# A change to a kernel

A Trainium2 kernel in Tile for eight cores. Each change is traced through the code before it is run; then its result is given, and at the end why.

## The inputs

From the reference program:

~~~python
kernel_name = 'mk_perceiver_d1_seqx_r4_c2b384'
~~~

The reference program's inputs, by name, type and shape, before any split over the cores:

~~~text
x: bfloat16 [32, 32, 256]
ctx_1024: bfloat16 [32, 257, 256]
L0_xattn_Wq: bfloat16 [256, 256]
L0_xattn_bq: bfloat16 [256]
L0_xattn_Wk: bfloat16 [256, 256]
L0_xattn_bk: bfloat16 [256]
L0_xattn_Wv: bfloat16 [256, 256]
L0_xattn_bv: bfloat16 [256]
L0_attn_Wq: bfloat16 [256, 1024]
L0_attn_Wk: bfloat16 [256, 1024]
L0_attn_Wv: bfloat16 [256, 1024]
L0_attn_Wo: bfloat16 [1024, 256]
L0_attn_W_feat: bfloat16 [64, 128]
L0_ffn_w1: bfloat16 [1024, 256]
L0_ffn_w2: bfloat16 [256, 1024]
~~~

## The kernel

This version passes the check below.

~~~python
from concourse import bass, mybir
from concourse.masks import make_identity
from concourse.kernels.custom_comms.mesh import tile_mesh_allgather_device
ACT = mybir.ActivationFunctionType
ALU = mybir.AluOpType
AX = mybir.AxisListType
BF = mybir.dt.bfloat16
I16 = mybir.dt.int16
F32 = mybir.dt.float32
GROUPS = [list(range(8))]
def input_shard_spec():
    core = ("core_a", "core_b", "hbm")
    return {"x": (core, None, None), "ctx_1024": (core, None, None),
            "L0_ffn_w1": (core, None), "L0_ffn_w2": (None, core)}
SCHEDULE = (
    "P1 0 | q6 | q5 | P2 1 | E1 A | P0 2 | E2 D | S1 A | P3 3 | E0 A | S2 D | L1 4 5 | E3 A | S0 D | L2 6 "
    "0 | Xb1 | S3 D | L0 1 2 | Xa1 | L3 3 5 | Xa2 | Xb2 | V1 4 | Xa3 | V0 6 | VE1 D | Xb3 | Aa1 0 | Ab1 | "
    "Aa2 3 | Xa0 | Ab2 | Aa3 4 | K1 | Ab3 | K2 | q7 5 | Xb0 | K3 | N2 0 | q8 | VE0 A | N3 1 | Ya2 | Aa0 3 "
    "| GT | Ya3 | Ab0 | Yb2 | Yb3 | N1 4 | K0 | Yc3 | N0 2 | Ya1 | Yc2 | T3 | Ya0 | Yb1 | Z3 A | T2 | Yb0 "
    "| Yc1 | Z2 A | W3 | Yc0 | T1 | Z1 D | T0 | W2 | Z0 D | W1 | W0 "
)
def kernel(tc, ins, outs):
    nc = tc.nc
    x, ctx = ins["x"], ins["ctx_1024"]
    out = outs[0]
    with tc.sbuf_pool(name="w", bufs=1) as wp, tc.sbuf_pool(name="work", bufs=2) as sp, \
            tc.sbuf_pool(name="grp", bufs=4) as gp, tc.psum_pool(name="ps", bufs=1) as pp:
        def load(eng, name, shape, src):
            t = wp.tile(shape, BF, name=name)
            eng.dma_start(out=t[:], in_=src)
            return t
        def rows(ap):
            return ap.rearrange("(c p) d -> p c d", p=128)
        def small(name, n=1):
            return gp.tile([128, n], F32, name=name)
        def bank(i, shape, dt=F32):
            return pp.tile(shape, dt, name=f"b{i}")
        zero = wp.tile([128, 128], BF, name="zero")
        nc.vector.memset(zero[:], 0.0)
        xt = wp.tile([128, 256], BF, name="xt")
        wqx = wp.tile([128, 2, 256], BF, name="wqx")
        wkx = wp.tile([128, 2, 256], BF, name="wkx")
        wvx = wp.tile([128, 2, 256], BF, name="wvx")
        cx = wp.tile([128, 4, 2, 256], BF, name="cx")
        bq = wp.tile([128, 2, 1], BF, name="bq")
        w2 = wp.tile([128, 2, 128], BF, name="w2")
        ctx_pairs = [ctx[2 * h:2 * h + 2, 0:256, :].rearrange("b (p c) d -> p b (c d)", c=2) for h in range(2)]
        nc.scalar.dma_start(out=wqx[:], in_=rows(ins["L0_xattn_Wq"][:, :]))
        nc.scalar.dma_start(out=bq[:], in_=ins["L0_xattn_bq"][:].rearrange("(c p) -> p c", p=128).unsqueeze(2),
                            allow_slow_non_contiguous=True)
        nc.scalar.preload_act_table_set("natural_log_exp_and_others")
        nc.sync.dma_start(out=xt[:], in_=x[:, :, :].rearrange("b s d -> (b s) d"))
        nc.sync.dma_start(out=wkx[:], in_=rows(ins["L0_xattn_Wk"][:, :]))
        nc.sync.dma_start(out=cx[:, 0:2].rearrange("p b c d -> p b (c d)"), in_=ctx_pairs[0])
        nc.sync.dma_start(out=cx[:, 2:4].rearrange("p b c d -> p b (c d)"), in_=ctx_pairs[1])
        w1 = load(nc.sync, "w1", [128, 256], ins["L0_ffn_w1"][:, :])
        nc.sync.dma_start(out=w2[:], in_=rows(ins["L0_ffn_w2"][:, :]))
        nc.sync.dma_start(out=wvx[:], in_=rows(ins["L0_xattn_Wv"][:, :]))
        bv = load(nc.sync, "bv", [128, 256], ins["L0_xattn_bv"][:].partition_broadcast(128))
        wq = load(nc.sync, "wq", [128, 2, 1024], rows(ins["L0_attn_Wq"][:, :]))
        wk = load(nc.sync, "wk", [128, 2, 1024], rows(ins["L0_attn_Wk"][:, :]))
        wf = wp.tile([128, 128], BF, name="wf")
        for h in range(2):
            nc.sync.dma_start(out=wf[h * 64:(h + 1) * 64], in_=ins["L0_attn_W_feat"][:, :])
        idb = wp.tile([128, 128], BF, name="idb")
        make_identity(nc, idb[:])
        eps = wp.tile([128, 2], F32, name="eps")
        nc.gpsimd.memset(eps[:, 0:1], 1e-5)
        nc.gpsimd.memset(eps[:, 1:2], 65536e-5)
        cl = load(nc.gpsimd, "cl", [4, 256], ctx[:, 256, :])
        mhalf = wp.tile([128, 1], F32, name="mhalf")
        nc.gpsimd.memset(mhalf[:], -0.5)
        blk = wp.tile([128, 4], BF, name="blk")
        nc.gpsimd.memset(blk[:], 1.0)
        nc.gpsimd.affine_select(out=blk[:], in_=blk[:], compare_op=ALU.is_ge, fill=0.0, base=0,
                                pattern=[[-32, 4]], channel_multiplier=1)
        nc.gpsimd.affine_select(out=blk[:], in_=blk[:], compare_op=ALU.is_ge, fill=0.0, base=31,
                                pattern=[[32, 4]], channel_multiplier=-1)
        mask = wp.tile([128, 32], BF, name="mask")
        nc.gpsimd.memset(mask[:], 1.0)
        for b in range(4):
            r = slice(b * 32, b * 32 + 32)
            nc.gpsimd.affine_select(out=mask[r], in_=mask[r], compare_op=ALU.is_ge, fill=0.0, base=0,
                                    pattern=[[1, 32]], channel_multiplier=-1)
        nhalf = wp.tile([128, 128], BF, name="nhalf")
        nc.gpsimd.memset(nhalf[:], -0.5)
        ones = wp.tile([128, 128], F32, name="ones")
        nc.gpsimd.memset(ones[:], 1.0)
        vext = wp.tile([128, 16, 65], BF, name="vext")
        nc.gpsimd.memset(vext[:, :, 64:65], 1.0)
        xpb = wp.tile([128, 256], F32, name="xpb")
        nc.gpsimd.tensor_tensor(xpb[:], xt[:], bv[:], ALU.add)
        sums = wp.tile([128, 2], F32, name="sums")
        allsums = wp.tile([128, 8, 2], F32, name="allsums")
        wtm = wp.tile([128, 4, 128], BF, name="wtm")
        wta = wp.tile([128, 8, 4, 128], BF, name="wta")
        x1 = wp.tile([128, 256], F32, name="x1")
        x2 = wp.tile([128, 256], F32, name="x2")
        every = wp.tile([128, 8, 256], BF, name="every")
        xs2 = small("xs2")
        xc3 = wp.tile([128, 257], F32, name="xc3")
        nc.gpsimd.memset(xc3[:, 256:257], 256e-5 * 1e-5 ** 0.5)
        ac, dv = nc.scalar.copy, nc.vector.tensor_copy
        def warm(tile, n, cols=512):
            for _ in range(n):
                nc.tensor.matmul(tile[:, 0:cols], lhsT=zero[:],
                                 rhs=zero[:].unsqueeze(1).to_broadcast([128, cols // 128, 128]), start=True, stop=True)
        def transpose256(src, b, evac):
            pt = bank(b, [128, 2, 128], BF)
            for c in range(2):
                nc.tensor.transpose(pt[:, c], src[:, c * 128:(c + 1) * 128], idb[:])
            dst = sp.tile([128, 2, 128], BF, name="xnt")
            evac(dst[:], pt[:])
            return dst
        def stats(src):
            st = small("st", 6)
            nc.vector.bn_stats(st[:], src)
            mv = small("mv", 2)
            nc.vector.bn_aggr(mv[:], st[:])
            lg = small("lg")
            nc.scalar.activation(lg[:], mv[:, 1:2], ACT.Ln, bias=eps[:, 0:1])
            rs = small("rs")
            nc.scalar.activation(rs[:], lg[:], ACT.Exp, scale=-0.5)
            xc = sp.tile([128, 256], BF, name="xc")
            nc.vector.tensor_scalar(xc[:], src, mv[:, 0:1], None, ALU.subtract)
            return rs, xc
        def scaled(xc, rs):
            xn = sp.tile([128, 256], BF, name="xn")
            nc.vector.tensor_scalar(xn[:], xc[:], rs[:], None, ALU.mult)
            return xn
        ENGINES = {mybir.EngineType.PE, mybir.EngineType.Activation, mybir.EngineType.DVE}
        with tc.manual_schedule(engines=ENGINES):
            junkp = pp.tile([128, 512], F32, name="pacc")
            warm(junkp, 7)
            xn = scaled(*reversed(stats(xt[:])))
            mt = wp.tile([128, 2, 256], BF, name="mt")
            for dc in range(2):
                pm = bank(dc, [128, 256])
                for ec in range(2):
                    nc.tensor.matmul(pm[:], lhsT=wqx[:, ec, dc * 128:(dc + 1) * 128], rhs=wkx[:, ec],
                                     start=(ec == 0), stop=(ec == 1))
                ac(mt[:, dc], pm[:])
            pb = bank(6, [128, 2])
            for c in range(2):
                for ec in range(2):
                    nc.tensor.matmul(pb[:, c:c + 1], lhsT=wkx[:, ec, c * 128:(c + 1) * 128], rhs=bq[:, ec],
                                     start=(ec == 0), stop=(ec == 1))
            bqk = wp.tile([128, 2], F32, name="bqk")
            dv(bqk[:], pb[:])
            xnt = transpose256(xn, 2, dv)
            ctxt = wp.tile([128, 2, 4, 258], BF, name="ctxt")
            def ctx_t(b, i):
                pt = bank(i, [128, 2, 256], BF)
                for c in range(2):
                    for dc in range(2):
                        nc.tensor.transpose(pt[:, dc, c * 128:(c + 1) * 128], cx[:, b, c, dc * 128:(dc + 1) * 128], idb[:])
                return lambda evac: evac(ctxt[:, :, b, 0:256], pt[:])
            ctx_t(0, 3)(ac)
            ev1 = ctx_t(1, 4)
            ev1(dv)
            pq = [bank(5, [128, 128]), bank(6, [128, 128])]
            for c in (1, 0):
                for dc in range(2):
                    nc.tensor.matmul(pq[c][:], lhsT=mt[:, dc, c * 128:(c + 1) * 128], rhs=xnt[:, dc],
                                     start=(dc == 0), stop=(dc == 1))
            qkt = sp.tile([128, 2, 128], BF, name="qkt")
            nc.scalar.activation(qkt[:, 1], pq[1][:], ACT.Identity, bias=bqk[:, 1:2])
            nc.vector.tensor_scalar(qkt[:, 0], pq[0][:], bqk[:, 0:1], None, ALU.add)
            ctx_t(2, 0)(ac)
            ev3 = ctx_t(3, 1)
            pt = bank(2, [128, 2, 4], BF)
            for dc in range(2):
                nc.tensor.transpose(pt[:, dc], cl[:, dc * 128:(dc + 1) * 128], idb[0:4, 0:4])
            ev3(dv)
            dv(ctxt[:, :, :, 256], pt[:])
            ps = bank(3, [128, 257])
            for dc in range(2):
                for b in range(4):
                    nc.tensor.matmul(ps[b * 32:(b + 1) * 32], lhsT=qkt[:, dc, b * 32:(b + 1) * 32],
                                     rhs=ctxt[:, dc, b, 0:257], start=(dc == 0), stop=(dc == 1),
                                     tile_position=(0, b * 32), skip_group_check=True)
            for i, w in enumerate((w1[:], w2[:].rearrange("p a b -> p (a b)"))):
                jw = sp.tile([128, 256], BF, name="junk")
                nc.scalar.activation(jw[:], w, ACT.Abs, accum_out=sums[:, i:i + 1])
            tile_mesh_allgather_device(tc, allsums[:], sums[:], "R p f -> S p R f", replica_groups=GROUPS)
            wv = load(nc.gpsimd, "wv", [128, 2, 1024], rows(ins["L0_attn_Wv"][:, :]))
            wo = load(nc.gpsimd, "wo", [128, 8, 256], rows(ins["L0_attn_Wo"][:, :]))
            wvt = wp.tile([128, 2, 256], BF, name="wvt")
            pt = bank(4, [128, 2, 256], BF)
            for ec in range(2):
                for dc in range(2):
                    nc.tensor.transpose(pt[:, dc, ec * 128:(ec + 1) * 128], wvx[:, ec, dc * 128:(dc + 1) * 128], idb[:])
            warm(junkp, 1)
            nmx = small("nmx")
            nc.vector.reduce_max(nmx[:], ps[:], axis=AX.X, negate=True)
            pr = sp.tile([128, 257], BF, name="pr")
            zz = small("zz")
            nc.scalar.activation(pr[:], ps[:], ACT.Exp, bias=nmx[:], accum_out=zz[:])
            prm = sp.tile([128, 4], BF, name="prm")
            nc.vector.tensor_scalar(prm[:], blk[:], pr[:, 256:257], None, ALU.mult)
            rz = small("rz")
            nc.vector.reciprocal(rz[:], zz[:])
            pt2 = bank(5, [128, 3, 128], BF)
            for c in range(2):
                nc.tensor.transpose(pt2[:, c], pr[:, c * 128:(c + 1) * 128], idb[:])
            pt3 = bank(6, [128, 128], BF)
            nc.tensor.transpose(pt3[0:4], prm[:], idb[:])
            prt = sp.tile([128, 3, 128], BF, name="prt")
            dv(prt[:, 0:2], pt2[:, 0:2])
            ac(prt[0:4, 2], pt3[0:4])
            ac(wvt[:], pt[:])
            py = bank(0, [128, 2, 128])
            for dc in range(2):
                for c in range(2):
                    for b in range(4):
                        nc.tensor.matmul(py[:, dc, b * 32:(b + 1) * 32], lhsT=cx[:, b, c, dc * 128:(dc + 1) * 128],
                                         rhs=prt[:, c, b * 32:(b + 1) * 32], start=(dc == 0 and c == 0 and b == 0),
                                         stop=False, skip_group_check=True)
            for dc in range(2):
                nc.tensor.matmul(py[:, dc], lhsT=cl[:, dc * 128:(dc + 1) * 128], rhs=prt[0:4, 2], start=False,
                                 stop=(dc == 1), skip_group_check=True)
            yt = sp.tile([128, 2, 128], BF, name="yt")
            dv(yt[:], py[:])
            warm(junkp, 2)
            po = bank(1, [128, 256])
            for dc in range(2):
                nc.tensor.matmul(po[:], lhsT=yt[:, dc], rhs=wvt[:, dc], start=(dc == 0), stop=(dc == 1))
            nc.vector.scalar_tensor_tensor(x1[:], po[:], rz[:], xpb[:], ALU.mult, ALU.add)
            psum = bank(3, [128, 2, 8])
            nc.tensor.matmul(psum[:], lhsT=ones[:], rhs=allsums[:].rearrange("p r w -> p w r"), start=True, stop=True)
            warm(junkp, 5)
            tot, sw, ri, swd = (wp.tile([128, 2], F32, name=n) for n in ("tot", "sw", "ri", "swd"))
            wi = wp.tile([128, 4, 128], I16, name="wi")
            rs, xc = stats(x1[:])
            nc.vector.reduce_sum(tot[:], psum[:], axis=AX.X)
            nc.vector.tensor_scalar(sw[:], tot[:], 1.0 / 262144, 1e-5, ALU.mult, ALU.max)
            xn2 = scaled(xc, rs)
            nc.vector.reciprocal(ri[:], sw[:])
            nc.vector.tensor_scalar(swd[:], sw[:], 1.0 / 127, None, ALU.mult)
            xnt2 = transpose256(xn2, 2, dv)
            pacc_bank = pp.tile([128, 512], F32, name="pacc")
            pacc, pacc2 = pacc_bank[:, 0:256], pacc_bank[:, 256:512]
            G = [dict() for _ in range(4)]
            pvs, q, wdone = {}, {}, []
            def op_P(g, s, d):
                d["pqk"] = bank(s[0], [128, 2, 2, 128])
                for a, w in ((0, wq), (1, wk)):
                    for c in range(2):
                        cc = 2 * g + c
                        for dc in range(2):
                            nc.tensor.matmul(d["pqk"][:, a, c], lhsT=w[:, dc, cc * 128:(cc + 1) * 128],
                                             rhs=xnt2[:, dc], start=(dc == 0), stop=(dc == 1))
            def op_E(g, s, d, eng):
                d["qk"] = gp.tile([128, 2, 2, 128], BF, name="qk")
                (dv if eng == "D" else ac)(d["qk"][:], d["pqk"][:])
            def op_S(g, s, d, eng):
                d["sq"] = gp.tile([128, 2, 2, 128], BF, name="sq")
                if eng == "A":
                    nc.scalar.activation(d["sq"][:], d["qk"][:], ACT.Square)
                else:
                    (nc.vector if eng == "D" else nc.gpsimd).tensor_tensor(d["sq"][:], d["qk"][:], d["qk"][:], ALU.mult)
            def op_L(g, s, d):
                d["pl"] = [bank(i, [128, 2, 2, 128]) for i in s]
                for w, name in ((wf, "qk"), (nhalf, "sq")):
                    for p in range(2):
                        r = slice(p * 64, p * 64 + 64)
                        nc.tensor.matmul(d["pl"][p][:], lhsT=w[r], rhs=d[name][r], start=(name == "qk"),
                                         stop=(name == "sq"))
            def op_X(g, s, d, p):
                d["ft", p] = gp.tile([128, 2, 2, 128], BF, name=f"ft{p}")
                nc.scalar.activation(d["ft", p][:], d["pl"][p][:], ACT.Exp)
            def op_A(g, s, d, p):
                if s:
                    d["pa"] = bank(s[0], [128, 4, 32])
                for c in range(2):
                    for b in range(4):
                        r = slice(b * 32, b * 32 + 32)
                        nc.tensor.matmul(d["pa"][r, c * 2 + p], lhsT=d["ft", p][:, 1, c, r], rhs=d["ft", p][:, 0, c, r],
                                         start=True, stop=True, tile_position=(0, b * 32), skip_group_check=True)
            def op_K(g, s, d):
                d["am"] = gp.tile([128, 4, 32], BF, name="am")
                nc.vector.tensor_tensor(d["am"][:], d["pa"][:], mask[:].unsqueeze(1).to_broadcast([128, 4, 32]), ALU.mult)
            def op_N(g, s, d):
                pn = bank(s[0], [128, 512])
                d["pn"] = pn[:, 0:260].rearrange("p (h e) -> p h e", h=4)
                d["pt"] = pn[:, 260:388].bitcast(BF).rearrange("p (c t) -> p c t", c=2)
                for h in range(4):
                    for b in range(4):
                        r = slice(b * 32, b * 32 + 32)
                        nc.tensor.matmul(d["pn"][r, h], lhsT=d["am"][r, h], rhs=vext[r, g * 4 + h], start=True,
                                         stop=True, tile_position=(b * 32, b * 32), skip_group_check=True)
            def op_Y(g, s, d, part):
                if part == 0:
                    d["dn"] = small("dn", 4)
                    nc.vector.tensor_scalar(d["dn"][:], d["pn"][:, :, 64], 128e-6, None, ALU.add)
                elif part == 1:
                    d["rd"] = small("rd", 4)
                    nc.vector.reciprocal(d["rd"][:], d["dn"][:])
                else:
                    d["y2"] = gp.tile([128, 4, 64], BF, name="y2")
                    nc.vector.tensor_tensor(d["y2"][:], d["pn"][:, :, 0:64],
                                            d["rd"][:].unsqueeze(2).to_broadcast([128, 4, 64]), ALU.mult)
            def op_T(g, s, d):
                for c in range(2):
                    nc.tensor.transpose(d["pt"][:, c], d["y2"][:, 2 * c:2 * c + 2], idb[:])
            def op_Z(g, s, d, eng):
                d["y2t"] = gp.tile([128, 2, 128], BF, name="y2t")
                (dv if eng == "D" else ac)(d["y2t"][:], d["pt"][:])
            def op_W(g, s, d):
                for c in range(2):
                    nc.tensor.matmul(pacc[:], lhsT=d["y2t"][:, c], rhs=wo[:, g * 2 + c],
                                     start=(not wdone and c == 0), stop=(len(wdone) == 3 and c == 1))
                wdone.append(g)
            def op_V(v, s):
                pvs[v] = bank(s[0], [128, 512])
                for dc in range(2):
                    nc.tensor.matmul(pvs[v][:], lhsT=xnt2[:, dc], rhs=wv[:, dc, v * 512:(v + 1) * 512],
                                     start=(dc == 0), stop=(dc == 1))
            def op_VE(v, eng):
                (dv if eng == "D" else ac)(vext[:, v * 8:(v + 1) * 8, 0:64], pvs[v][:].rearrange("p (h e) -> p h e", h=8))
            def op_q(i, s):
                if i in (5, 6):
                    k = i - 5
                    src = w2[:].rearrange("p a b -> p (a b)") if k else w1[:]
                    nc.vector.tensor_scalar(wi[:, 2 * k:2 * k + 2].rearrange("p a b -> p (a b)"), src, ri[:, k:k + 1],
                                            None, ALU.mult)
                elif i == 7:
                    q["pt"] = bank(s[0], [128, 4, 128], BF)
                    for c in range(4):
                        nc.tensor.transpose(q["pt"][:, c], wi[:, c].bitcast(BF), idb[:])
                else:
                    nc.vector.tensor_scalar(wtm[:], q["pt"][:].bitcast(I16), -1.0, 1.0, ALU.max, ALU.min)
            for item in SCHEDULE.split("|"):
                name, *slots = item.split()
                eng = slots.pop() if slots and not slots[-1].isdigit() else None
                slots = [int(i) for i in slots]
                g = int(name[-1]) if name[-1].isdigit() else 0
                if name == "F":
                    warm(pacc2, slots[0], 256)
                elif name == "GT":
                    nc.scalar.preload_act_table(ACT.Gelu)
                elif name[0] == "q":
                    op_q(g, slots)
                elif name[:2] == "VE":
                    op_VE(g, eng)
                elif name[0] == "V":
                    op_V(g, slots)
                elif name[0] in "ESZ":
                    {"E": op_E, "S": op_S, "Z": op_Z}[name[0]](g, slots, G[g], eng)
                elif name[0] in "XAY":
                    {"X": op_X, "A": op_A, "Y": op_Y}[name[0]](g, slots, G[g], "abc".index(name[1]))
                else:
                    {"P": op_P, "L": op_L, "K": op_K, "N": op_N, "T": op_T, "W": op_W}[name[0]](g, slots, G[g])
            nc.vector.scalar_tensor_tensor(x2[:], pacc[:], 1.0, x1[:], ALU.mult, ALU.add, accum_out=xs2[:])
            tile_mesh_allgather_device(tc, wta[:].rearrange("p r a b -> p r (a b)"), wtm[:].rearrange("p a b -> p (a b)"),
                                       "R p f -> S p R f", replica_groups=GROUPS)
            junkf = bank(6, [128, 512])
            warm(junkf, 6)
            nc.vector.tensor_scalar(xc3[:, 0:256], x2[:], 256.0, xs2[:], ALU.mult, ALU.subtract)
            am1 = small("am1")
            nc.vector.tensor_reduce(am1[:], xc3[:], axis=AX.X, op=ALU.max, apply_absolute_value=True)
            junk = sp.tile([128, 256], BF, name="junk")
            ssq = small("ssq")
            nc.scalar.activation(junk[:], xc3[:, 0:256], ACT.Square, scale=1.0 / 16, accum_out=ssq[:])
            rs3 = small("rs")
            nc.gpsimd.tensor_tensor(ssq[:], ssq[:], eps[:, 1:2], ALU.add)
            nc.gpsimd.tensor_tensor(rs3[:], ssq[:], mhalf[:], ALU.pow)
            k1 = small("k1")
            nc.vector.reciprocal(k1[:], am1[:])
            ai = sp.tile([128, 2, 128], I16, name="ai")
            nc.vector.tensor_scalar(ai[:].rearrange("p a b -> p (a b)"), xc3[:, 0:256], k1[:], 127.0, ALU.mult, ALU.mult)
            pt = bank(0, [128, 2, 128], BF)
            for c in range(2):
                nc.tensor.transpose(pt[:, c], ai[:, c].bitcast(BF), idb[:])
            at = sp.tile([128, 2, 128], BF, name="at")
            nc.vector.tensor_scalar(at[:], pt[:].bitcast(I16), -128.0, 127.0, ALU.max, ALU.min)
            g1 = small("g1")
            nc.vector.tensor_scalar(g1[:], am1[:], rs3[:], swd[:, 0:1], ALU.mult, ALU.mult)
            ge = sp.tile([128, 1024], BF, name="ge")
            am2 = small("am2", 3)
            for v, (lo, hi_) in enumerate(((0, 2), (2, 5), (5, 8))):
                cols = slice(lo * 128, hi_ * 128)
                ph = bank(1 + v, [128, hi_ - lo, 128])
                for ic in range(2):
                    nc.tensor.matmul(ph[:], lhsT=at[:, ic], rhs=wta[:, lo:hi_, ic], start=(ic == 0), stop=(ic == 1))
                nc.scalar.activation(ge[:, cols], ph[:].rearrange("p a b -> p (a b)"), ACT.Gelu, scale=g1[:])
                nc.vector.tensor_reduce(am2[:, v:v + 1], ge[:, cols], axis=AX.X, op=ALU.max, apply_absolute_value=True)
                if v == 1:
                    nc.vector.scalar_tensor_tensor(am2[:, 0:1], am2[:, 0:1], 1e-5, am2[:, 1:2], ALU.max, ALU.max)
            warm(junkf, 6)
            amh = small("amh")
            nc.vector.tensor_tensor(amh[:], am2[:, 0:1], am2[:, 2:3], ALU.max)
            k2 = small("k2")
            nc.vector.reciprocal(k2[:], amh[:])
            hi = sp.tile([128, 8, 128], I16, name="hi")
            ht = sp.tile([128, 8, 128], BF, name="ht")
            po = bank(0, [128, 256])
            pts = []
            for v in range(2):
                r = slice(v * 4, v * 4 + 4)
                nc.vector.tensor_scalar(hi[:, r].rearrange("p a b -> p (a b)"), ge[:, v * 512:(v + 1) * 512], k2[:], 127.0,
                                        ALU.mult, ALU.mult)
                pt = bank(4 + v, [128, 4, 128], BF)
                for c in range(4):
                    nc.tensor.transpose(pt[:, c], hi[:, v * 4 + c].bitcast(BF), idb[:])
                pts.append(pt)
            osc = small("osc")
            nc.vector.tensor_scalar(osc[:], amh[:], swd[:, 1:2], None, ALU.mult)
            for v in range(2):
                r = slice(v * 4, v * 4 + 4)
                nc.vector.tensor_scalar(ht[:, r], pts[v][:].bitcast(I16), -128.0, 127.0, ALU.max, ALU.min)
                for ic in range(v * 4, v * 4 + 4):
                    nc.tensor.matmul(po[:], lhsT=ht[:, ic], rhs=wta[:, ic, 2:4], start=(ic == 0), stop=(ic == 7))
            fin = sp.tile([128, 256], BF, name="fin")
            nc.vector.scalar_tensor_tensor(fin[:], po[:], osc[:], x2[:], ALU.mult, ALU.add)
        pieces = [slice(b * 32, b * 32 + 32) for b in range(4)]
        with tc.collective(replica_groups=GROUPS, shared_outs=[every[:]], sems=4) as cc:
            incs = [cc.remote_dma_broadcast_einops(every[r], fin[r], remote_sem=sem, repeat="R p f -> S p R f")
                    for r, sem in zip(pieces, cc.sems)]
            for r, sem, inc in zip(pieces, cc.sems, incs):
                cc.wait_inc(sem, inc, acquire=[every[r]])
        rows_out = out[:, :, :].rearrange("(r b) s d -> b s r d", r=8)
        for b, r in enumerate(pieces):
            (nc.scalar if b % 2 else nc.sync).dma_start(out=rows_out[b], in_=every[r])
~~~

## The check

Each version is built for the chip and then run in the instruction-level simulator with its race detector on. The run must end, and the outputs must be finite and agree with the reference within bounds. A version can fail by a data race, a semaphore race, a deadlock, NaN or inf, wrong values, a read of memory that it has not written, or a refusal by the build. The simulator fills memory that was never written with NaN and refuses most reads of bytes that still belong to an earlier tile. Tile gives a tile its slot at its first write; tiles of one tag take their slots in the order in which the code first writes them, while other ready work may be reordered; a deadlock over slots is found when the kernel is built. The race detector takes semaphore waits and drains, with what follows from them, as order. Queue order serves between TensorE's matmuls and transposes, except in the row-tile case below; on another engine it does not order a compute instruction's write after an earlier compute instruction's read, whatever the distance. It also counts as data races, when nothing orders them, two engines on one PSUM bank and 32-partition quadrant, reads included; two matmuls from different row tiles of one tiling mode into one bank and quadrant; and two Pool instructions in which different Q7 cores both read or both write the same 16 partitions, the cores being counted from each operand's start partition. A wait on an engine's compute instruction covers its earlier compute instructions. Most reads of SBUF or PSUM bytes last written under another tensor's name are refused, padding included.

## Change 1, to the kernel above

~~~diff
--- before.py
+++ after.py
@@ -12,12 +12,14 @@
     core = ("core_a", "core_b", "hbm")
     return {"x": (core, None, None), "ctx_1024": (core, None, None),
             "L0_ffn_w1": (core, None), "L0_ffn_w2": (None, core)}
+UNSCALED = 3
 SCHEDULE = (
-    "P1 0 | q6 | q5 | P2 1 | E1 A | P0 2 | E2 D | S1 A | P3 3 | E0 A | S2 D | L1 4 5 | E3 A | S0 D | L2 6 "
-    "0 | Xb1 | S3 D | L0 1 2 | Xa1 | L3 3 5 | Xa2 | Xb2 | V1 4 | Xa3 | V0 6 | VE1 D | Xb3 | Aa1 0 | Ab1 | "
-    "Aa2 3 | Xa0 | Ab2 | Aa3 4 | K1 | Ab3 | K2 | q7 5 | Xb0 | K3 | N2 0 | q8 | VE0 A | N3 1 | Ya2 | Aa0 3 "
-    "| GT | Ya3 | Ab0 | Yb2 | Yb3 | N1 4 | K0 | Yc3 | N0 2 | Ya1 | Yc2 | T3 | Ya0 | Yb1 | Z3 A | T2 | Yb0 "
-    "| Yc1 | Z2 A | W3 | Yc0 | T1 | Z1 D | T0 | W2 | Z0 D | W1 | W0 "
+    "P2 0 | PW | q1 | XS | q2 | q3 | MB 1 | q4 D | P1 2 | q6 D | LR | q5 D | XR | q7 3 | P0 4 | XM | E1 D "
+    "| P3 5 | V0 6 | S1 D | E3 A | q8 | L1 1 2 | E0 D | VE0 A | S3 D | V1 5 | Xb1 | S0 D | Xa1 | L3 3 6 | "
+    "E2 D | Aa1 4 | Xa3 | Ab1 | S2 D | L0 2 1 | K1 | Xb3 | VE1 D | L2 0 3 | Xa0 | Aa3 4 | Xb0 | Ab3 | N1 "
+    "6 | K3 | Xb2 | Aa0 5 | Ya1 | Ab0 | Yb1 | N3 2 | K0 | Xa2 | Ya3 | Yc1 | N0 1 | GT | Aa2 4 | Ya0 | Ab2 "
+    "| Yb3 | Yb0 | T1 | K2 | Yc0 | N2 3 | Yc3 | T0 | Z1 A | Ya2 | T3 | Yb2 | Z0 A | W1 | Yc2 | Z3 A | W0 "
+    "| T2 | W3 | Z2 D | W2 "
 )
 def kernel(tc, ins, outs):
     nc = tc.nc
@@ -53,10 +55,10 @@
         nc.sync.dma_start(out=wkx[:], in_=rows(ins["L0_xattn_Wk"][:, :]))
         nc.sync.dma_start(out=cx[:, 0:2].rearrange("p b c d -> p b (c d)"), in_=ctx_pairs[0])
         nc.sync.dma_start(out=cx[:, 2:4].rearrange("p b c d -> p b (c d)"), in_=ctx_pairs[1])
+        bv = load(nc.sync, "bv", [128, 256], ins["L0_xattn_bv"][:].partition_broadcast(128))
         w1 = load(nc.sync, "w1", [128, 256], ins["L0_ffn_w1"][:, :])
         nc.sync.dma_start(out=w2[:], in_=rows(ins["L0_ffn_w2"][:, :]))
         nc.sync.dma_start(out=wvx[:], in_=rows(ins["L0_xattn_Wv"][:, :]))
-        bv = load(nc.sync, "bv", [128, 256], ins["L0_xattn_bv"][:].partition_broadcast(128))
         wq = load(nc.sync, "wq", [128, 2, 1024], rows(ins["L0_attn_Wq"][:, :]))
         wk = load(nc.sync, "wk", [128, 2, 1024], rows(ins["L0_attn_Wk"][:, :]))
         wf = wp.tile([128, 128], BF, name="wf")
@@ -64,9 +66,8 @@
             nc.sync.dma_start(out=wf[h * 64:(h + 1) * 64], in_=ins["L0_attn_W_feat"][:, :])
         idb = wp.tile([128, 128], BF, name="idb")
         make_identity(nc, idb[:])
-        eps = wp.tile([128, 2], F32, name="eps")
+        eps = wp.tile([128, 1], F32, name="eps")
         nc.gpsimd.memset(eps[:, 0:1], 1e-5)
-        nc.gpsimd.memset(eps[:, 1:2], 65536e-5)
         cl = load(nc.gpsimd, "cl", [4, 256], ctx[:, 256, :])
         mhalf = wp.tile([128, 1], F32, name="mhalf")
         nc.gpsimd.memset(mhalf[:], -0.5)
@@ -88,18 +89,28 @@
         nc.gpsimd.memset(ones[:], 1.0)
         vext = wp.tile([128, 16, 65], BF, name="vext")
         nc.gpsimd.memset(vext[:, :, 64:65], 1.0)
+        cmat = wp.tile([128, 2, 256], BF, name="cmat")
+        nc.gpsimd.memset(cmat[:], -1.0 / 256)
+        nc.gpsimd.affine_select(out=cmat[:], in_=cmat[:], compare_op=ALU.not_equal, fill=255.0 / 256, base=0,
+                                pattern=[[128, 2], [-1, 256]], channel_multiplier=1)
+        mcol = wp.tile([128, 1], BF, name="mcol")
+        nc.gpsimd.memset(mcol[:], 1.0 / 256)
         xpb = wp.tile([128, 256], F32, name="xpb")
+        xpm = wp.tile([128, 1], F32, name="xpm")
+        bvs = wp.tile([128, 1], F32, name="bvs")
+        xpc = wp.tile([128, 256], F32, name="xpc")
         nc.gpsimd.tensor_tensor(xpb[:], xt[:], bv[:], ALU.add)
         sums = wp.tile([128, 2], F32, name="sums")
         allsums = wp.tile([128, 8, 2], F32, name="allsums")
         wtm = wp.tile([128, 4, 128], BF, name="wtm")
         wta = wp.tile([128, 8, 4, 128], BF, name="wta")
-        x1 = wp.tile([128, 256], F32, name="x1")
+        x1c = wp.tile([128, 256], F32, name="x1c")
+        x1m = wp.tile([128, 1], F32, name="x1m")
+        x2m = wp.tile([128, 1], F32, name="x2m")
         x2 = wp.tile([128, 256], F32, name="x2")
         every = wp.tile([128, 8, 256], BF, name="every")
-        xs2 = small("xs2")
         xc3 = wp.tile([128, 257], F32, name="xc3")
-        nc.gpsimd.memset(xc3[:, 256:257], 256e-5 * 1e-5 ** 0.5)
+        nc.gpsimd.memset(xc3[:, 256:257], 1e-5 * 1e-5 ** 0.5)
         ac, dv = nc.scalar.copy, nc.vector.tensor_copy
         def warm(tile, n, cols=512):
             for _ in range(n):
@@ -118,12 +129,12 @@
             mv = small("mv", 2)
             nc.vector.bn_aggr(mv[:], st[:])
             lg = small("lg")
-            nc.scalar.activation(lg[:], mv[:, 1:2], ACT.Ln, bias=eps[:, 0:1])
+            nc.scalar.activation(lg[:], mv[:, 1:2], ACT.Ln, bias=eps[:])
             rs = small("rs")
             nc.scalar.activation(rs[:], lg[:], ACT.Exp, scale=-0.5)
             xc = sp.tile([128, 256], BF, name="xc")
             nc.vector.tensor_scalar(xc[:], src, mv[:, 0:1], None, ALU.subtract)
-            return rs, xc
+            return rs, xc, mv
         def scaled(xc, rs):
             xn = sp.tile([128, 256], BF, name="xn")
             nc.vector.tensor_scalar(xn[:], xc[:], rs[:], None, ALU.mult)
@@ -132,7 +143,8 @@
         with tc.manual_schedule(engines=ENGINES):
             junkp = pp.tile([128, 512], F32, name="pacc")
             warm(junkp, 7)
-            xn = scaled(*reversed(stats(xt[:])))
+            rs1, xc1, mv1 = stats(xt[:])
+            xn = scaled(xc1, rs1)
             mt = wp.tile([128, 2, 256], BF, name="mt")
             for dc in range(2):
                 pm = bank(dc, [128, 256])
@@ -148,6 +160,9 @@
             bqk = wp.tile([128, 2], F32, name="bqk")
             dv(bqk[:], pb[:])
             xnt = transpose256(xn, 2, dv)
+            nc.vector.reduce_sum(bvs[:], bv[:], axis=AX.X)
+            nc.gpsimd.tensor_scalar(xpm[:], bvs[:], 1.0 / 256, mv1[:, 0:1], ALU.mult, ALU.add)
+            nc.gpsimd.tensor_scalar(xpc[:], xpb[:], xpm[:], None, ALU.subtract)
             ctxt = wp.tile([128, 2, 4, 258], BF, name="ctxt")
             def ctx_t(b, i):
                 pt = bank(i, [128, 2, 256], BF)
@@ -184,13 +199,17 @@
                 nc.scalar.activation(jw[:], w, ACT.Abs, accum_out=sums[:, i:i + 1])
             tile_mesh_allgather_device(tc, allsums[:], sums[:], "R p f -> S p R f", replica_groups=GROUPS)
             wv = load(nc.gpsimd, "wv", [128, 2, 1024], rows(ins["L0_attn_Wv"][:, :]))
-            wo = load(nc.gpsimd, "wo", [128, 8, 256], rows(ins["L0_attn_Wo"][:, :]))
-            wvt = wp.tile([128, 2, 256], BF, name="wvt")
-            pt = bank(4, [128, 2, 256], BF)
-            for ec in range(2):
-                for dc in range(2):
-                    nc.tensor.transpose(pt[:, dc, ec * 128:(ec + 1) * 128], wvx[:, ec, dc * 128:(dc + 1) * 128], idb[:])
-            warm(junkp, 1)
+            wo = wp.tile([128, 8, 257], BF, name="wo")
+            wos = wp.tile([128, 8, 128], F32, name="wos")
+            nc.gpsimd.dma_start(out=wo[:, :, 0:256], in_=rows(ins["L0_attn_Wo"][:, :]))
+            wvt = wp.tile([128, 2, 257], BF, name="wvt")
+            pt = bank(4, [128, 2, 256])
+            ptm = bank(2, [128, 2])
+            for dc in range(2):
+                for ec in range(2):
+                    lhsT = wvx[:, ec, dc * 128:(dc + 1) * 128]
+                    nc.tensor.matmul(pt[:, dc], lhsT=lhsT, rhs=cmat[:, ec], start=(ec == 0), stop=(ec == 1))
+                    nc.tensor.matmul(ptm[:, dc:dc + 1], lhsT=lhsT, rhs=mcol[:], start=(ec == 0), stop=(ec == 1))
             nmx = small("nmx")
             nc.vector.reduce_max(nmx[:], ps[:], axis=AX.X, negate=True)
             pr = sp.tile([128, 257], BF, name="pr")
@@ -208,7 +227,8 @@
             prt = sp.tile([128, 3, 128], BF, name="prt")
             dv(prt[:, 0:2], pt2[:, 0:2])
             ac(prt[0:4, 2], pt3[0:4])
-            ac(wvt[:], pt[:])
+            ac(wvt[:, :, 0:256], pt[:])
+            ac(wvt[:, :, 256], ptm[:])
             py = bank(0, [128, 2, 128])
             for dc in range(2):
                 for c in range(2):
@@ -222,26 +242,47 @@
             yt = sp.tile([128, 2, 128], BF, name="yt")
             dv(yt[:], py[:])
             warm(junkp, 2)
-            po = bank(1, [128, 256])
+            po = bank(1, [128, 257])
             for dc in range(2):
                 nc.tensor.matmul(po[:], lhsT=yt[:, dc], rhs=wvt[:, dc], start=(dc == 0), stop=(dc == 1))
-            nc.vector.scalar_tensor_tensor(x1[:], po[:], rz[:], xpb[:], ALU.mult, ALU.add)
+            xc = sp.tile([128, 256], BF, name="xc")
+            nc.vector.scalar_tensor_tensor(xc[:], po[:, 0:256], rz[:], xpc[:], ALU.mult, ALU.add)
             psum = bank(3, [128, 2, 8])
             nc.tensor.matmul(psum[:], lhsT=ones[:], rhs=allsums[:].rearrange("p r w -> p w r"), start=True, stop=True)
-            warm(junkp, 5)
+            warm(junkp, 2)
             tot, sw, ri, swd = (wp.tile([128, 2], F32, name=n) for n in ("tot", "sw", "ri", "swd"))
             wi = wp.tile([128, 4, 128], I16, name="wi")
-            rs, xc = stats(x1[:])
-            nc.vector.reduce_sum(tot[:], psum[:], axis=AX.X)
-            nc.vector.tensor_scalar(sw[:], tot[:], 1.0 / 262144, 1e-5, ALU.mult, ALU.max)
-            xn2 = scaled(xc, rs)
-            nc.vector.reciprocal(ri[:], sw[:])
-            nc.vector.tensor_scalar(swd[:], sw[:], 1.0 / 127, None, ALU.mult)
-            xnt2 = transpose256(xn2, 2, dv)
+            xct = transpose256(xc, 2, dv)
+            x1r = wp.tile([128, 256], F32, name="x1r")
+            nc.scalar.activation(x1r[:], po[:, 0:256], ACT.Copy, scale=rz[:])
+            nc.scalar.activation(x1m[:], po[:, 256:257], ACT.Identity, scale=rz[:], bias=xpm[:])
+            nc.gpsimd.tensor_tensor(x1c[:], x1r[:], xpc[:], ALU.add)
+            xsq = sp.tile([128, 2, 128], BF, name="xsq")
+            lgt = wp.tile([128, 128], F32, name="lgt")
+            rst = wp.tile([128, 128], F32, name="rst")
+            xnt2 = wp.tile([128, 2, 128], BF, name="xnt2")
             pacc_bank = pp.tile([128, 512], F32, name="pacc")
-            pacc, pacc2 = pacc_bank[:, 0:256], pacc_bank[:, 256:512]
+            pacc, pacc2 = pacc_bank[:, 0:257], pacc_bank[:, 384:512]
             G = [dict() for _ in range(4)]
             pvs, q, wdone = {}, {}, []
+            def op_R(name, s):
+                if name == "XS":
+                    nc.vector.tensor_tensor(xsq[:], xct[:], xct[:], ALU.mult)
+                elif name == "MB":
+                    q["pm"] = bank(s[0], [128, 128])
+                    for dc in range(2):
+                        nc.tensor.matmul(q["pm"][:], lhsT=nhalf[:], rhs=xsq[:, dc], start=(dc == 0), stop=(dc == 1))
+                elif name == "LR":
+                    nc.scalar.activation(lgt[:], q["pm"][:], ACT.Ln, scale=-2.0 / 256, bias=eps[:])
+                elif name == "PW":
+                    nc.gpsimd.tensor_tensor(wos[:], wo[:, :, 0:128], wo[:, :, 128:256], ALU.add)
+                    for n in (64, 32, 16, 8, 4, 2, 1):
+                        nc.gpsimd.tensor_tensor(wos[:, :, 0:n], wos[:, :, 0:n], wos[:, :, n:2 * n], ALU.add)
+                    nc.gpsimd.tensor_scalar(wo[:, :, 256], wos[:, :, 0], 1.0 / 256, None, ALU.mult)
+                elif name == "XR":
+                    nc.scalar.activation(rst[:], lgt[:], ACT.Exp, scale=-0.5)
+                else:
+                    nc.vector.tensor_tensor(xnt2[:], xct[:], rst[:].unsqueeze(1).to_broadcast([128, 2, 128]), ALU.mult)
             def op_P(g, s, d):
                 d["pqk"] = bank(s[0], [128, 2, 2, 128])
                 for a, w in ((0, wq), (1, wk)):
@@ -249,10 +290,16 @@
                         cc = 2 * g + c
                         for dc in range(2):
                             nc.tensor.matmul(d["pqk"][:, a, c], lhsT=w[:, dc, cc * 128:(cc + 1) * 128],
-                                             rhs=xnt2[:, dc], start=(dc == 0), stop=(dc == 1))
+                                             rhs=(xct if g < UNSCALED else xnt2)[:, dc], start=(dc == 0),
+                                             stop=(dc == 1))
             def op_E(g, s, d, eng):
                 d["qk"] = gp.tile([128, 2, 2, 128], BF, name="qk")
-                (dv if eng == "D" else ac)(d["qk"][:], d["pqk"][:])
+                if g < UNSCALED:
+                    nc.vector.tensor_tensor(d["qk"][:].rearrange("p a c t -> p (a c) t"),
+                                            d["pqk"][:].rearrange("p a c t -> p (a c) t"),
+                                            rst[:].unsqueeze(1).to_broadcast([128, 4, 128]), ALU.mult)
+                else:
+                    (dv if eng == "D" else ac)(d["qk"][:], d["pqk"][:])
             def op_S(g, s, d, eng):
                 d["sq"] = gp.tile([128, 2, 2, 128], BF, name="sq")
                 if eng == "A":
@@ -318,12 +365,20 @@
                                      start=(dc == 0), stop=(dc == 1))
             def op_VE(v, eng):
                 (dv if eng == "D" else ac)(vext[:, v * 8:(v + 1) * 8, 0:64], pvs[v][:].rearrange("p (h e) -> p h e", h=8))
-            def op_q(i, s):
-                if i in (5, 6):
+            def op_q(i, s, eng):
+                if i == 1:
+                    nc.vector.reduce_sum(tot[:], psum[:], axis=AX.X)
+                elif i == 2:
+                    nc.vector.tensor_scalar(sw[:], tot[:], 1.0 / 262144, 1e-5, ALU.mult, ALU.max)
+                elif i == 3:
+                    nc.vector.reciprocal(ri[:], sw[:])
+                elif i == 4:
+                    eng.tensor_scalar(swd[:], sw[:], 1.0 / 127, None, ALU.mult)
+                elif i in (5, 6):
                     k = i - 5
                     src = w2[:].rearrange("p a b -> p (a b)") if k else w1[:]
-                    nc.vector.tensor_scalar(wi[:, 2 * k:2 * k + 2].rearrange("p a b -> p (a b)"), src, ri[:, k:k + 1],
-                                            None, ALU.mult)
+                    eng.tensor_scalar(wi[:, 2 * k:2 * k + 2].rearrange("p a b -> p (a b)"), src, ri[:, k:k + 1],
+                                      None, ALU.mult)
                 elif i == 7:
                     q["pt"] = bank(s[0], [128, 4, 128], BF)
                     for c in range(4):
@@ -336,11 +391,13 @@
                 slots = [int(i) for i in slots]
                 g = int(name[-1]) if name[-1].isdigit() else 0
                 if name == "F":
-                    warm(pacc2, slots[0], 256)
+                    warm(pacc2, 2 * slots[0], 128)
                 elif name == "GT":
                     nc.scalar.preload_act_table(ACT.Gelu)
+                elif name in ("XS", "MB", "LR", "XR", "XM", "PW"):
+                    op_R(name, slots)
                 elif name[0] == "q":
-                    op_q(g, slots)
+                    op_q(g, slots, nc.gpsimd if eng == "P" else nc.vector)
                 elif name[:2] == "VE":
                     op_VE(g, eng)
                 elif name[0] == "V":
@@ -351,20 +408,22 @@
                     {"X": op_X, "A": op_A, "Y": op_Y}[name[0]](g, slots, G[g], "abc".index(name[1]))
                 else:
                     {"P": op_P, "L": op_L, "K": op_K, "N": op_N, "T": op_T, "W": op_W}[name[0]](g, slots, G[g])
-            nc.vector.scalar_tensor_tensor(x2[:], pacc[:], 1.0, x1[:], ALU.mult, ALU.add, accum_out=xs2[:])
+            nc.vector.scalar_tensor_tensor(xc3[:, 0:256], pacc[:, 0:256], pacc[:, 256:257], x1c[:], ALU.subtract,
+                                           ALU.add)
             tile_mesh_allgather_device(tc, wta[:].rearrange("p r a b -> p r (a b)"), wtm[:].rearrange("p a b -> p (a b)"),
                                        "R p f -> S p R f", replica_groups=GROUPS)
             junkf = bank(6, [128, 512])
             warm(junkf, 6)
-            nc.vector.tensor_scalar(xc3[:, 0:256], x2[:], 256.0, xs2[:], ALU.mult, ALU.subtract)
             am1 = small("am1")
             nc.vector.tensor_reduce(am1[:], xc3[:], axis=AX.X, op=ALU.max, apply_absolute_value=True)
             junk = sp.tile([128, 256], BF, name="junk")
             ssq = small("ssq")
             nc.scalar.activation(junk[:], xc3[:, 0:256], ACT.Square, scale=1.0 / 16, accum_out=ssq[:])
             rs3 = small("rs")
-            nc.gpsimd.tensor_tensor(ssq[:], ssq[:], eps[:, 1:2], ALU.add)
+            nc.gpsimd.tensor_tensor(ssq[:], ssq[:], eps[:], ALU.add)
             nc.gpsimd.tensor_tensor(rs3[:], ssq[:], mhalf[:], ALU.pow)
+            nc.gpsimd.tensor_tensor(x2m[:], x1m[:], pacc[:, 256:257], ALU.add)
+            nc.gpsimd.tensor_scalar(x2[:], xc3[:, 0:256], x2m[:], None, ALU.add)
             k1 = small("k1")
             nc.vector.reciprocal(k1[:], am1[:])
             ai = sp.tile([128, 2, 128], I16, name="ai")
~~~

### Trace

1. The diff, hunk by hunk.
   - `UNSCALED = 3` is added, and `SCHEDULE` has a new order, new bank numbers and the items PW, XS, MB, LR, XR, XM and q1 to q4.
   - The `bv` load moves earlier on sync.
   - `eps` shrinks to [128,1].
   - New SBUF tiles: `cmat`, `mcol`, `xpm`, `bvs`, `xpc`, `x1c`, `x1m`, `x2m`. `x1` and `xs2` go, and the constant in `xc3[:, 256]` changes.
   - `stats` also returns `mv`. `reduce_sum` of `bv` and two Pool instructions build `xpm` and `xpc`.
   - `wo` becomes [128,8,257] and `wos` is new. `wvt` becomes [128,2,257], built by matmuls in banks 4 and 2.
   - `po` is [128,257]. `xc` is written directly from it, then `xct`, `x1r`, `x1m`, `x1c`.
   - `op_R` is added. `op_P`, `op_E` and `op_q` change, and `pacc` is 257 columns wide.
   - The tail writes `xc3` from `pacc`. Two Pool instructions produce `x2m` and `x2`.

2. `cmat`. The affine value is p + 128c - e, so the fill 255/256 lands where e equals the input row, and -1/256 stays elsewhere. That is the centring matrix, written whole by memset before the select. `mcol` holds 1/256.

3. `wvt` in PSUM. `pt = bank(4, [128, 2, 256])` is fp32, 2048 bytes, exactly one bank. `ptm = bank(2, [128, 2])` reuses bank 2 after `dv(ctxt[:, :, :, 256], pt[:])`. Could `start` clear an open group? For dc=0 the ec=0 and ec=1 matmuls finish before dc=1 starts, in each bank. The Trainium skill's PSUM page says a first matmul clears bits, not data, so the finished column stays. Both banks are read by `ac(...)` into `wvt[:, :, 0:256]` and `wvt[:, :, 256]`, which covers all 257 columns.

4. First-half values. `xpm` is sum(bv)/256 + mean(x), and `xpc = xpb - xpm` is centred. `po[:, 0:256]*rz + xpc` is the centred x1, and `x1m` is column 256 times rz plus `xpm`, the mean. Pool reads `bvs`, `mv1`, `xpb` and `xpm`, all SBUF. `x1c` is read on Pool from `x1r` and `xpc`, again SBUF; the PSUM read of `po` is done by ScalarE through `x1r`. These operands are legal.

5. The scale. MB multiplies `nhalf` (-0.5) by `xsq`, giving -S/2 for each token on every partition. LR applies scale -2/256 and bias 1e-5, giving S/256 + 1e-5, and XR gives its -1/2 power. `rst` indexes tokens in the free dimension, which suits `xct` as [feature, chunk, token] and `pqk` as [feature, a, c, token]. XR precedes E1, the first user. XM precedes P3, V0 and V1, the users of `xnt2`; P2, P1 and P0 use `xct` since g < 3.

6. Banks of the schedule.
   - P2 takes 0, MB 1, P1 2, q7 3, P0 4, P3 5, V0 6.
   - L1 takes 1 and 2 after LR and E1. V1 takes 5 after E3. L3 takes 3 and 6 after q8 and VE0. Aa1 takes 4 after E0.
   - L0 takes 2 and 1 after Xa1 and Xb1. L2 takes 0 and 3 after E2 and Xa3. Aa3 takes 4 after K1. N1 takes 6 after Xb3.
   - Aa0 takes 5 after VE1, N3 takes 2 after Xa0, N0 takes 1 after Xb0, Aa2 takes 4 after K3, N2 takes 3 after Xb2.
   Each last reader stands in the text before the new first write, so no slot cycle appears. MB in bank 1 follows the readers of `po`, all emitted before the schedule.

7. PW. `wos` is filled by adding column halves of `wo[:, :, 0:256]`, then folded with n = 64, 32, ..., 1, leaving the sum at index 0. The last instruction writes `wo[:, :, 256]`. Every column that `op_W` reads is written by then. All operands start at partition 0, so each core keeps its own 16 partitions. SBUF only, hence legal.

8. `pacc`. 257 fp32 columns are 1028 bytes, within one bank, and `op_W` supplies `wo[:, g * 2 + c]` with 257 columns. The order W1, W0, W3, W2 gives start on W1 and stop when `len(wdone) == 3`, on W2. Column 256 is the mean of the attention output.

9. Tail arithmetic. `xc3 = (pacc - pacc[256]) + x1c` is the centred x2 unscaled by 256. The square with scale 1/16 sums to the variance, so `eps` 1e-5 matches, where 65536e-5 matched the former factor 256. The floor `1e-5 * 1e-5 ** 0.5` loses the same factor. The VectorE instruction takes one PSUM tensor and a PSUM pointer scalar; the skill's PSUM page says pointer scalars do not count towards the one-tensor limit.

10. The Pool pair in the tail. The first line is `nc.gpsimd.tensor_tensor(x2m[:], x1m[:], pacc[:, 256:257], ALU.add)`. Where does its second input live? `pacc` is `pacc_bank[:, 0:257]`, and `pacc_bank = pp.tile([128, 512], F32, name="pacc")`, with `pp` opened by `tc.psum_pool(name="ps", bufs=1)`. No SBUF copy is made between `op_W` and this line, and no rebinding of `pacc` intervenes. The operand is therefore column 256 of a PSUM bank, read by GpSimd.

11. Is that permitted by any route? The Trainium skill's PSUM page states that GpSimd can neither read nor write PSUM and that a GpSimd instruction with a PSUM operand fails the back end's verifier. The engine is named explicitly as `nc.gpsimd`, so there is no engine choice that could move it. Other Pool lines in the kernel (`ssq`, `rs3`, `xpc`, `x1c`, `wos`) take SBUF operands throughout; this is the sole exception. The following `x2` line reads `xc3` and `x2m`, both SBUF.

12. Remaining places. The new SBUF growth is a few KiB per partition, small against the space. `x2` is read only by the last `scalar_tensor_tensor`, after its Pool write. `op_q` with no letter picks `nc.vector`, and `q4 D`, `q5 D`, `q6 D` do as well. `F` does not occur in the schedule.

13. Weighing. The arithmetic, banks and first writes close. The Pool read of `pacc[:, 256:257]` is unconditional and independent of the schedule, and it is met while the kernel is built, before any simulated instruction could race or give a number. The forecast is a refusal by the build over an operand the hardware does not allow.

Verdict before the run: the build refuses it (chance of passing: 3 in 100).

### Result

The version was refused by the build.

~~~text
ValueError: I-718 (InstTensorTensor): ins[1], tensor 'pacc_374', is in PSUM, which the Pool engine (nc.gpsimd) cannot read or write, and the compiler refuses it. Issue this instruction on nc.vector or nc.scalar, or give it a tensor in SBUF
~~~

## Trying a fix

Steps 10 and 11 found this fault. The InstTensorTensor is the one writing `x2m`; `ins[1]` is `pacc[:, 256:257]`, and `pacc_374` is the PSUM tile behind it. The repair has to issue that add on an engine that reads PSUM; no other Pool line has a PSUM operand.

~~~diff
--- before.py
+++ after.py
@@ -423,5 +423,5 @@
             nc.gpsimd.tensor_tensor(ssq[:], ssq[:], eps[:], ALU.add)
             nc.gpsimd.tensor_tensor(rs3[:], ssq[:], mhalf[:], ALU.pow)
-            nc.gpsimd.tensor_tensor(x2m[:], x1m[:], pacc[:, 256:257], ALU.add)
+            nc.vector.tensor_tensor(x2m[:], x1m[:], pacc[:, 256:257], ALU.add)
             nc.gpsimd.tensor_scalar(x2[:], xc3[:, 0:256], x2m[:], None, ALU.add)
             k1 = small("k1")
~~~

VectorE may read PSUM, and this add has one PSUM input beside the SBUF tile `x1m`. Pool then reads `x2m` and `xc3`, both in SBUF, behind a wait that Tile places. No tile or bank is added, and the last matmul into `pacc` already precedes the add. The remaining risk is a fault that the refusal hid, such as a late build check, a race in the new prologue or a value out of bounds; the bank order and the arithmetic recount cleanly. Chance of passing: 87 in 100.

The patched version passed the check.

The pass confirms that moving the add to VectorE cures the fault, with the program's arithmetic unchanged; the patched version was not run on a chip. The add leaves Pool and takes a place in VectorE's queue, between the `tensor_reduce` into `am1` and the reciprocal into `k1`. Changing the engine was not the only repair, as "has to" above says: the message also allows a tensor in SBUF, so VectorE or ScalarE could copy the column there and the add could stay on Pool.

## Why change 1 failed

The rule that decides the case is the one cited in step 11: GpSimd has no access to PSUM, and an instruction that asks for it is refused. Slots, order and values do not enter into it, and Tile cannot move an instruction whose engine is named. Before the change VectorE alone read `pacc`, in the line that wrote `x2`, and the operands of the Pool instructions were all in SBUF.

On a chip. The build refuses this version, so no program exists and nothing reaches a chip.

The trace in hindsight. The forecast was right, by the true cause. Step 10 decided it, following `pacc` through `pacc_bank` to `psum_pool`; step 11 added the engine rule.

Step 12 understates the growth as "a few KiB": the new `cmat`, `xpc`, `wos`, `x1r`, two buffers of `xsq`, `lgt`, `rst` and `xnt2` come to 9728 bytes per partition, 9.5 KiB, the [128, 1] tiles, the added columns of `wo` and `wvt` and padding aside. The patched version keeps these tiles, so space was no fault. Step 5 is wrong to call E1 "the first user" of `rst`: XM stands before E1 in `SCHEDULE` and already multiplies `xct` by `rst`. XR precedes both, so the order holds.

The patched version's pass also settles the doubts on banks, first writes and arithmetic in steps 3, 5, 6, 8 and 9, as far as the simulator goes.

To carry over. When a change moves arithmetic to `nc.gpsimd`, trace every operand, one-column slices included, back to the pool that allocated it; a PSUM pool behind any of them means a refusal.
